# A change to a kernel

A Trainium2 kernel in raw Bass. Each change is traced through the code before it is run; then its result is given, and at the end why.

## The inputs

From the reference program:

~~~python
kernel_name = 'mk_lm_tower_d1_tok_ids768_r4_ff0b1b'
~~~

The reference program's inputs, by name, type and shape:

~~~text
x: int32 [8, 256]
L0_tok_emb: float32 [8000, 192]
L0_tok_Wq: float32 [192, 768]
L0_tok_bq: float32 [768]
L0_tok_Wk: float32 [192, 768]
L0_tok_bk: float32 [768]
L0_tok_Wv: float32 [192, 768]
L0_tok_bv: float32 [768]
L0_tok_Wo: float32 [768, 192]
L0_tok_bo: float32 [192]
L0_tok_W1: float32 [192, 768]
L0_tok_b1: float32 [768]
L0_tok_W2: float32 [768, 192]
L0_tok_b2: float32 [192]
L0_tok_ln1_w: float32 [256, 192]
L0_tok_ln1_b: float32 [256, 192]
L0_tok_ln2_w: float32 [256, 192]
L0_tok_ln2_b: float32 [256, 192]
L0_attn_qkv_w: float32 [576, 192]
L0_attn_qkv_b: float32 [576]
L0_attn_proj_w: float32 [192, 192]
L0_attn_proj_b: float32 [192]
L0_attn_q_norm_w: float32 [16]
L0_attn_k_norm_w: float32 [16]
L0_ffn_gamma_in: float32 [192]
L0_ffn_slots1: float32 [8, 16, 192]
L0_ffn_gamma2: float32 [8, 192]
L0_ffn_w_slot2: float32 [8, 192, 768]
L0_ffn_w1: float32 [8, 4, 192, 1024]
L0_ffn_b1: float32 [8, 4, 1024]
L0_ffn_w2: float32 [8, 4, 512, 192]
L0_ffn_b2: float32 [8, 4, 192]
~~~

## The kernel

This version passes the check below. Parts that the changes do not touch are left out, as marked.

~~~python
from contextlib import ExitStack
import numpy as np
import concourse.bass as bass
from concourse import mybir
ALU = mybir.AluOpType
ACT = mybir.ActivationFunctionType
AX = mybir.AxisListType
F32 = mybir.dt.float32
BF16 = mybir.dt.bfloat16
U32 = mybir.dt.uint32
P = 128
BATCH, SEQ, DIM = 8, 256, 192
HALF = DIM // 2
AUG = HALF + 1
TILES = BATCH * SEQ // P
TPS = SEQ // P
TOK_HID = 768
HC = TOK_HID // P
HEADS, HDIM = 12, 16
QUADS, QH = 3, 4
SUM = HDIM
GROUP = 64
GPS = SEQ // GROUP
NGROUPS = BATCH * GPS
E1, S1, E2 = 8, 16, 4
MEAN = 4
HID = 512
REST = DIM - P
BUFS = 8
SLOT_BUFS = 3
NX = 4
EARLY = 4
ROWS = 4
W = 2
WIDE = 4
STEPS = BATCH // W
ROOT = float(DIM) ** 0.5
MASKED = -1.0e30
BIASED_OPERANDS = ("proj_t",)
# ... lines 40 to 46 stand in the diff
    pos = np.arange(SEQ, dtype=np.float32)[:, None]
    i = np.arange(DIM, dtype=np.float32)[None, :]
    ang = pos / np.power(np.float32(10000.0), i / np.float32(DIM))
    return np.where((np.arange(DIM) % 2 == 0)[None, :], np.sin(ang), np.cos(ang)).astype(np.float32)
class Shared:
    def __init__(self):
        self.t = {}
        self.own, self.before = [], []
        self.own_scope, self.before_scope = ExitStack(), ExitStack()
    def next_stage(self):
        self.before_scope.close()
        self.before, self.before_scope = self.own, self.own_scope
        self.own, self.own_scope = [], ExitStack()
    def stage_semaphore(self, semaphore):
        s = self.own_scope.enter_context(semaphore)
        self.own.append(s)
        return s
    def clear_before(self, sp):
        for s in self.before:
            sp.sem_clear(s)
def keep_busy(nc, g, bank, count):
    for _ in range(count):
        nc.tensor.matmul(g.ps[bank][:, 0:P], g.ident[:, :], g.ident[:, :], start=True, stop=True)
def token_mixer(nc, g):
    g.next_stage()
    with ExitStack() as ctx:
        def sb(name, shape, dt=F32):
            return [ctx.enter_context(nc.sbuf_tensor(f"{name}{s}", shape, dt)) for s in range(WIDE)]
        sem = lambda name: g.stage_semaphore(nc.semaphore(name))
        placed = sb("placed", [P, TPS, DIM])
        y = sb("y", [P, TPS, DIM])
        key_t = sb("key_t", [AUG, 2, SEQ])
        value = sb("value", [P, TPS, DIM])
        prob = sb("prob", [P, TPS, SEQ])
        prob_t = sb("prob_t", [P, TPS, SEQ])
        neg_max = sb("neg_max", [P, TPS])
        row_sum = sb("row_sum", [P, TPS])
        inv_sum = sb("inv_sum", [P, TPS])
        f_out = sb("f_out", [P, TPS, DIM])
        bn = sb("bn", [P, TPS, 6])
        one = lambda name, shape: ctx.enter_context(nc.sbuf_tensor(name, shape, F32))
        wq_t = one("wq_t", [P, HC, DIM + 1])
        wk_t = one("wk_t", [P, HC, DIM + 1])
        wv_t = one("wv_t", [P, HC, DIM + 1])
        w1_t = one("w1_t", [P, HC, DIM + 1])
        wo = one("wo", [P, HC, DIM])
        w2 = one("w2", [P, HC, DIM])
        tail_bias = one("tail_bias", [1, 2, DIM])
        last_row = one("last_row", [1, AUG])
        slots_raw = one("slots_raw", [P, DIM])
        slots_two = one("slots_two", [P, 2 * DIM])
        slots_sq = one("slots_sq", [P, DIM])
        slots_ss = one("slots_ss", [P, 1])
        slots_ln = one("slots_ln", [P, 1])
        slots_rn = one("slots_rn", [P, 1])
        stat = one("stat", [P, WIDE, 2])
        mean_sq = one("mean_sq", [P, WIDE])
        neg_var = one("neg_var", [P, WIDE])
        log_var = one("log_var", [P, WIDE])
        rstd = one("rstd", [P, WIDE])
        tok = {n: sem("tok_" + n) for n in (
            "placed", "turned", "turned_kept", "keys", "keys_kept", "values", "values_kept", "scores",
            "maxed", "exped", "inverted", "probs_turned", "probs_kept", "mixed", "added", "stats1",
            "stats2", "squared", "stats3", "stats_summed", "stats_kept", "var_ready", "logged", "rooted",
            "weighted", "normed", "fed", "gelued", "weight_made", "preset",
            "qk_preset", "zero_summed")}
        loaded_qk = [sem(f"loaded_qk{half}") for half in range(2)]
        loaded_vo, loaded_mlp = sem("loaded_vo"), sem("loaded_mlp")
        loaded_bias, loaded_slots, loaded_pos, loaded_ln = (
            sem("loaded_" + n) for n in ("bias", "slots", "pos", "ln"))
        zeroed, row_set, folded, fold_kept = sem("zeroed"), sem("row_set"), sem("folded"), sem("fold_kept")
# ... lines 118 to 123 stand in the diff
            return WIDE * (2 * i + which) + s + 1
        def norms(i, which):
            return 2 * i + which + 1
        STAT_BANK = g.ps[7]
        FOLDS = ((0, 1), (2, 3), (0, 2))
        HALVES = (slice(0, HC // 2), slice(HC // 2, HC))
        block = ctx.enter_context(nc.Block())
        def norm_stats_pe(pe, i, which):
            pe.wait_ge(tok["stats3"], norms(i, which))
            nc.tensor.matmul(STAT_BANK[:, 0:2 * WIDE], g.mean_all[:, :],
                             stat[:, :, :].rearrange("p s k -> p (s k)"), start=True, stop=True
                             ).then_inc(tok["stats_summed"], 1)
        @block.sync
        def _(sp):
            sp.dma_start(g.ids[:, :], g.d["ids"]).then_inc(g.ids_loaded, 16)
            for half, part in enumerate(HALVES):
                sp.dma_start(wq_t[:, part, :], g.d["wq_t"][:, part, :]).then_inc(loaded_qk[half], 16)
# ... lines 141 to 148 stand in the diff
                sp.dma_start(g.t[name], g.d[name]).then_inc(loaded_ln, 16)
# ... lines 150 to 156 stand in the diff
            nc.gpsimd.memset(g.ident[:, :], 0.0).then_inc(ident_zeroed, 1)
            pool.wait_ge(ident_zeroed, 1)
            nc.gpsimd.affine_select(out=g.ident[:, :], in_=g.ident[:, :], compare_op=ALU.not_equal, fill=1.0,
                                    base=0, pattern=[[-1, P]], channel_multiplier=1).then_inc(g.ident_made, 1)
            pool.wait_ge(g.ids_loaded, 16)
            for t in range(TILES):
                arrived = g.gathered[t // TPS] if t < WIDE * TPS else g.gathered_rest
                pool.indirect_dma_start(g.h[:, t, :], None, g.d["emb"],
                                        bass.IndirectOffsetOnAxis(ap=g.ids[:, t:t + 1], axis=0)
                                        ).then_inc(arrived, 16)
            nc.gpsimd.memset(g.average[:, :], 1.0 / MEAN).then_inc(masks_zeroed, 1)
            nc.gpsimd.memset(g.block_mask[:, :], 0.0).then_inc(masks_zeroed, 1)
            pool.wait_ge(masks_zeroed, 2)
            nc.gpsimd.affine_select(out=g.average[:, :], in_=g.average[:, :], compare_op=ALU.is_ge, fill=0.0,
                                    base=0, pattern=[[-MEAN, P // MEAN]], channel_multiplier=1
                                    ).then_inc(masks_zeroed, 1)
            nc.gpsimd.affine_select(out=g.block_mask[:, :], in_=g.block_mask[:, :], compare_op=ALU.is_ge,
                                    fill=MASKED, base=0, pattern=[[-S1, E1], [0, S1]], channel_multiplier=1
                                    ).then_inc(masks_zeroed, 1)
            pool.wait_ge(masks_zeroed, 4)
            nc.gpsimd.affine_select(out=g.average[:, :], in_=g.average[:, :], compare_op=ALU.is_ge, fill=0.0,
                                    base=MEAN - 1, pattern=[[MEAN, P // MEAN]], channel_multiplier=-1
                                    ).then_inc(g.masks_made, 1)
# ... lines 180 to 197 stand in the diff
            for s in range(2):
                nc.gpsimd.memset(g.val[s][:, :, :, SUM:SUM + 1], 1.0).then_inc(tok["preset"], 1)
            pool.wait_ge(tok["preset"], 4)
            for s in range(2):
                nc.gpsimd.memset(g.qk[s][:, :, HDIM:], 0.0).then_inc(tok["qk_preset"], 1)
            pool.wait_ge(tok["qk_preset"], 2)
            for s in range(2):
# ... lines 205 to 210 stand in the diff
                    nc.gpsimd.tensor_tensor(placed[s][:, :, :], g.h[:, ds(TPS * (WIDE * i + s), TPS), :],
                                            g.t["pos"], ALU.add).then_inc(tok["placed"], 1)
# ... lines 213 to 218 stand in the diff
            def fold_qk():
                for half in range(2):
                    pe.wait_ge(loaded_qk[half], 32)
                    for c in range(2):
                        for j in range(HC // 2 * half, HC // 2 * (half + 1)):
                            last = nc.tensor.matmul(g.ps[FOLDS[0][c]][0:AUG, 0:DIM + 1],
                                                    wk_t[:, j, c * HALF:c * HALF + AUG], wq_t[:, j, :],
                                                    start=(j == 0), stop=(j == HC - 1))
                        if half:
                            last.then_inc(folded, 1)
            def fold(n, c):
                lhs, rhs, loaded = ((wv_t, wo, loaded_vo), (w1_t, w2, loaded_mlp))[n - 1]
                pe.wait_ge(loaded, 32)
                bank = g.ps[FOLDS[n][c]]
                if n == 2:
                    pe.wait_ge(tok["probs_kept"], FOLDS[n][c] // 2 + 1)
                for j in range(HC):
                    last = nc.tensor.matmul(bank[0:AUG, 0:DIM], lhs[:, j, c * HALF:c * HALF + AUG], rhs[:, j, :],
                                            start=(j == 0), stop=(j == HC - 1 and c == 0))
                if c:
                    pe.wait_ge(zeroed, 1)
                    pe.wait_ge(row_set, 1)
                    pe.wait_ge(loaded_bias, 16)
                    last = nc.tensor.matmul(bank[0:AUG, 0:DIM], last_row[:, :], tail_bias[:, n - 1, :],
                                            start=False, stop=True)
                last.then_inc(folded, 1)
            def turn_slots():
                pe.wait_ge(slots_normed, 2)
                pe.wait_ge(tok["probs_kept"], 3)
                for c in range(3):
                    last = nc.tensor.transpose(g.ps[4][:, c * P:(c + 1) * P], slots_two[:, c * P:(c + 1) * P],
                                               g.ident[:, :])
                last.then_inc(slots_turned, 1)
            def turn(i, s):
                pe.wait_ge(tok["placed"], at(i, s))
                if i:
                    pe.wait_ge(tok["gelued"], WIDE * (i - 1) + s + 1)
                elif s < 2:
                    pe.wait_ge(fold_kept, 2 * s + 1)
                for c in range(2):
                    for t in range(TPS):
                        last = nc.tensor.transpose(
                            g.ps[2 * s][0:HALF, c * SEQ + t * P:c * SEQ + (t + 1) * P],
                            placed[s][:, t, c * HALF:(c + 1) * HALF], g.ident[:, :])
                last.then_inc(tok["turned"], 1)
            def keys(i, s):
                pe.wait_ge(tok["turned_kept"], nth(i, s, 0))
                if i:
                    pe.wait_ge(tok["stats_kept"], 2 * i)
                elif s < 2:
                    pe.wait_ge(fold_kept, 2 * (s + 1))
                for a in range(2):
# ... lines 271 to 356 left out
            turn(0, 2)
            keys(0, 0)
            keys(0, 1)
            turn(0, 3)
            keys(0, 2)
            keys(0, 3)
            for i in range(BATCH // WIDE):
                body(i, more=i + 1 < BATCH // WIDE)
        @block.scalar
        def _(act):
            for half, part in enumerate(HALVES):
                act.dma_start(wk_t[:, part, :], g.d["wk_t"][:, part, :]).then_inc(loaded_qk[half], 16)
            act.dma_start(wo[:, :, :], g.d["wo"]).then_inc(loaded_vo, 16)
            act.wait_ge(g.consts_set, 2)
            def slot_norms():
                act.wait_ge(loaded_slots, 16)
                nc.scalar.activation(slots_sq[:, :], slots_raw[:, :], ACT.Square,
                                     accum_out=slots_ss[:, :]).then_inc(slots_squared, 1)
                act.wait_ge(slots_squared, 1)
                nc.scalar.activation(slots_ln[:, :], slots_ss[:, :], ACT.Ln, bias=g.eps6[:, :]
                                     ).then_inc(slots_logged, 1)
                act.wait_ge(slots_logged, 1)
                nc.scalar.activation(slots_rn[:, :], slots_ln[:, :], ACT.Exp, scale=-0.5).then_inc(slots_rooted, 1)
            def keep_fold(c):
                act.wait_ge(folded, 4 + c + 1)
                nc.scalar.copy(g.mlp_fold[:, c, :], g.ps[FOLDS[2][c]][0:AUG, 0:DIM]).then_inc(fold_kept, 1)
            def keep_slots():
                act.wait_ge(slots_turned, 1)
                nc.scalar.copy(g.phi_t[:, :, :], g.ps[4][:, 0:3 * P].rearrange("p (c n) -> p c n", c=3)
                               ).then_inc(phi_kept, 1)
            def turned_copy(i, s, which, bank):
                act.wait_ge(tok["turned"], nth(i, s, which))
                nc.scalar.copy(g.xt[s][0:HALF, :, :], g.ps[bank][0:HALF, :].rearrange("p (c n) -> p c n", c=2)
                               ).then_inc(tok["turned_kept"], 1)
            def root(i, which):
                n = norms(i, which)
                act.wait_ge(tok["var_ready"], n)
                nc.scalar.activation(log_var[:, :], neg_var[:, :], ACT.Ln, bias=g.eps5[:, :], scale=-1.0
                                     ).then_inc(tok["logged"], 1)
                act.wait_ge(tok["logged"], n)
                nc.scalar.activation(rstd[:, :], log_var[:, :], ACT.Exp, scale=-0.5).then_inc(tok["rooted"], 1)
            nc.scalar.preload_act_table_set(EXP_LN)
            def body(i, more):
                for s in range(WIDE):
                    act.wait_ge(tok["values"], at(i, s))
                    nc.scalar.copy(value[s][:, :, :],
                                   g.ps[2 * s][:, 0:TPS * DIM].rearrange("p (t n) -> p t n", t=TPS)
                                   ).then_inc(tok["values_kept"], 1)
                for s in range(WIDE):
                    act.wait_ge(tok["maxed"], at(i, s))
                    for t in range(TPS):
                        nc.scalar.activation(prob[s][:, t, :], g.ps[2 * s + 1][:, t * SEQ:(t + 1) * SEQ], ACT.Exp,
# ... lines 409 to 415 stand in the diff
                if i == 0:
                    keep_fold(1)
                    keep_slots()
                for s in range(WIDE):
                    turned_copy(i, s, 1, 2 * s + 1)
                for s in range(WIDE):
                    act.wait_ge(tok["fed"], at(i, s))
                    nc.scalar.activation(f_out[s][:, :, :],
                                         g.ps[2 * s][:, 0:TPS * DIM].rearrange("p (t n) -> p t n", t=TPS),
                                         ACT.Gelu).then_inc(tok["gelued"], 1)
                nc.scalar.preload_act_table_set(EXP_LN)
                if more:
                    for s in range(WIDE):
                        turned_copy(i + 1, s, 0, 2 * s)
# ... lines 430 to 435 stand in the diff
        def _(dve):
            nc.vector.memset(g.eps6[:, :], 1e-6)
            nc.vector.memset(g.eps5[:, :], 1e-5)
            nc.vector.memset(g.eps_norms[:, :], 1e-11 / DIM)
            nc.vector.memset(g.eps_dim[:, :], 1e-6 / DIM)
            nc.vector.memset(g.rms_eps[:, :], 1e-6).then_inc(g.consts_set, 1)
            nc.vector.memset(last_row[:, :], 0.0).then_inc(zeroed, 1)
            nc.vector.memset(g.mean_all[:, :], 1.0 / P).then_inc(g.consts_set, 1)
            dve.wait_ge(zeroed, 1)
            nc.vector.memset(last_row[:, HALF:AUG], 1.0).then_inc(row_set, 1)
            for s in range(WIDE):
                nc.vector.memset(g.xt[s][HALF:AUG, :, :], 1.0).then_inc(g.ones_set, 1)
            def keep_fold(n, c):
                dve.wait_ge(folded, 2 * n + c + 1)
                fold = (g.qk_fold, g.vo_fold)[n]
                nc.vector.tensor_copy(fold[:, c, :], g.ps[FOLDS[n][c]][0:AUG, 0:fold.shape[2]]).then_inc(fold_kept, 1)
            def place(s):
                dve.wait_ge(g.gathered[s], 16 * TPS)
                if s == 0:
                    dve.wait_ge(loaded_pos, 16)
                nc.vector.tensor_tensor(placed[s][:, :, :], g.h[:, s * TPS:(s + 1) * TPS, :], g.t["pos"], ALU.add
                                        ).then_inc(tok["placed"], 1)
            def scale_slots():
                dve.wait_ge(slots_rooted, 1)
                for c in range(2):
                    nc.vector.tensor_scalar(slots_two[:, c * DIM:(c + 1) * DIM], slots_raw[:, :], slots_rn[:, :],
                                            ROOT, ALU.mult, ALU.mult).then_inc(slots_normed, 1)
            def added(i, which, s):
                return 3 * WIDE * i + (2 * WIDE + s + 1 if which else 2 * (s + 1))
            def sums(s, added):
                dve.wait_ge(tok["added"], added)
                for t in range(TPS):
                    nc.vector.bn_stats(bn[s][:, t, :], y[s][:, t, :]).then_inc(tok["stats1"], 1)
            def stats(i, which):
                for s in range(WIDE):
                    dve.wait_ge(tok["stats1"], 2 * nth(i, s, which))
                    nc.vector.bn_aggr(stat[:, s, :], bn[s][:, :, :]).then_inc(tok["stats2"], 1)
                dve.wait_ge(tok["stats2"], WIDE * norms(i, which))
                nc.vector.tensor_tensor(mean_sq[:, :], stat[:, :, 0], stat[:, :, 0], ALU.mult
                                        ).then_inc(tok["squared"], 1)
                dve.wait_ge(tok["squared"], 2 * norms(i, which) - 1)
                nc.vector.tensor_tensor(stat[:, :, 1], stat[:, :, 1], mean_sq[:, :], ALU.add
                                        ).then_inc(tok["stats3"], 1)
            def norm(i, which, weight, bias, out):
                n = norms(i, which)
                dve.wait_ge(tok["stats_summed"], n)
                nc.vector.tensor_copy(stat[:, :, :], STAT_BANK[:, 0:2 * WIDE].rearrange("p (s k) -> p s k", k=2)
                                      ).then_inc(tok["stats_kept"], 1)
                dve.wait_ge(tok["stats_kept"], n)
                nc.vector.tensor_tensor(mean_sq[:, :], stat[:, :, 0], stat[:, :, 0], ALU.mult
                                        ).then_inc(tok["squared"], 1)
                dve.wait_ge(tok["squared"], 2 * n)
                nc.vector.tensor_tensor(neg_var[:, :], mean_sq[:, :], stat[:, :, 1], ALU.subtract
                                        ).then_inc(tok["var_ready"], 1)
                for s in range(WIDE + 1):
                    if s < WIDE:
                        nc.vector.scalar_tensor_tensor(out=y[s][:, :, :], in0=y[s][:, :, :],
                                                       scalar=stat[:, s, 0:1], in1=weight,
                                                       op0=ALU.subtract, op1=ALU.mult).then_inc(tok["weighted"], 1)
                    if s == 1:
                        dve.wait_ge(tok["rooted"], n)
                    if s:
                        dve.wait_ge(tok["weighted"], nth(i, s - 1, which))
                        nc.vector.scalar_tensor_tensor(out=out(s - 1), in0=y[s - 1][:, :, :],
                                                       scalar=rstd[:, s - 1:s], in1=bias, op0=ALU.mult, op1=ALU.add
                                                       ).then_inc(tok["normed"], 1)
            keep_fold(0, 0)
            place(0)
            keep_fold(0, 1)
            place(1)
            keep_fold(1, 0)
            place(2)
            keep_fold(1, 1)
            place(3)
            for i in range(BATCH // WIDE):
                for s in range(WIDE):
                    dve.wait_ge(tok["keys"], at(i, s))
# ... lines 513 to 518 stand in the diff
                                            g.ps[2 * s + 1][:, :].rearrange("p (t n) -> p t n", t=TPS),
                                            AX.X, ALU.max, negate=True).then_inc(tok["maxed"], 1)
                for s in range(WIDE):
                    dve.wait_ge(tok["probs_turned"], at(i, s))
                    nc.vector.tensor_copy(prob_t[s][:, :, :],
                                          g.ps[2 * s][:, :].rearrange("p (m n) -> p m n", m=TPS)
                                          ).then_inc(tok["probs_kept"], 1)
# ... lines 526 to 533 stand in the diff
                    dve.wait_ge(tok["mixed"], at(i, s))
                    dve.wait_ge(tok["inverted"], at(i, s))
                    for t in range(TPS):
                        nc.vector.scalar_tensor_tensor(
                            out=y[s][:, t, :], in0=g.ps[2 * s + 1][:, t * DIM:(t + 1) * DIM],
                            scalar=inv_sum[s][:, t:t + 1], in1=placed[s][:, t, :], op0=ALU.mult, op1=ALU.add
                            ).then_inc(tok["added"], 1)
                sums(WIDE - 1, added(i, 0, WIDE - 1))
                stats(i, 0)
                if i == 0:
                    dve.wait_ge(loaded_ln, 16 * 4)
                norm(i, 0, g.t["ln_w1"], g.t["ln_b1"], lambda s: y[s][:, :, :])
                for s in range(WIDE):
                    dve.wait_ge(tok["gelued"], at(i, s))
                    nc.vector.tensor_tensor(y[s][:, :, :], y[s][:, :, :], f_out[s][:, :, :], ALU.add
                                            ).then_inc(tok["added"], 1)
                    if s:
                        sums(s - 1, added(i, 1, s - 1))
                sums(WIDE - 1, added(i, 1, WIDE - 1))
                stats(i, 1)
                norm(i, 1, g.t["ln_w2"], g.t["ln_b2"],
                     lambda s: g.h[:, ds(TPS * (WIDE * i + s), TPS), :])
def attention(nc, g):
    g.next_stage()
    QK = 2 * TPS * HEADS
    with ExitStack() as ctx:
        sb = lambda name, shape, dt=F32: ctx.enter_context(nc.sbuf_tensor(name, shape, dt))
        sem = lambda name: g.stage_semaphore(nc.semaphore("att_" + name))
        val, weight = g.val, g.qk_weight
        bn = sb("att_bn", [P, TPS, 6])
        mv = sb("att_mv", [P, TPS, 2])
        log_v = sb("att_log", [P, TPS])
        rstd = sb("att_rstd", [P, TPS])
        x = sb("att_x", [P, TPS * DIM])
        x_t = sb("att_x_t", [P, 3, P])
        sq = sb("att_sq", [P, TPS, 2 * DIM])
        ss = sb("att_ss", [P, QK])
        log_s = sb("att_log_s", [P, QK])
        rms = sb("att_rms", [P, QK])
        prob = [sb(f"att_prob{u}", [P, 2, TPS, SEQ]) for u in range(2)]
        out_t = sb("att_out_t", [P, QUADS, SEQ])
        out_bn = sb("att_out_bn", [P, TILES, 6])
        out_log = sb("att_out_log", [P, TILES])
        inv = sb("att_inv", [P, TPS, HEADS])
        mixed = sb("att_mixed", [P, TPS, HEADS, HDIM])
        mixed_t = g.xt[2]
        S = {n: sem(n) for n in (
            "ones_set", "stats", "mean_var", "logged", "rooted", "normed", "x_turned", "x_kept", "qk_made",
            "squared", "qk_kept", "summed", "rms_logged", "rms_rooted", "first_scaled", "first_weighted",
            "scaled", "weighted", "v_made", "v_kept", "filled", "fill_kept_s", "fill_kept_v",
            "max_scored", "maxed", "max_turned", "max_kept", "scored", "half_exped", "exped", "mixed", "out_kept",
            "out_turned", "inverted", "divided", "mixed_turned", "mixed_kept", "projected", "added",
            "out_stats", "out_mean_var", "out_logged", "out_rooted", "out_centred", "tokens_made")}
# ... lines 587 to 590 left out
        def heads(n, t, w):
            return g.qk[n % 2][:, (2 * t + w) * HEADS:(2 * t + w + 1) * HEADS, 0:HDIM]
        def both(n, t):
            return g.qk[n % 2][:, 2 * t * HEADS:2 * (t + 1) * HEADS, 0:HDIM]
# ... lines 595 to 601 left out
        def _(pe):
# ... lines 603 to 614 left out
            def features(cols, half):
                for t in range(TPS):
                    if half:
                        rows = slice(t * GROUP, (t + 1) * GROUP)
                        last = nc.tensor.matmul(g.ps[FRONT[t]][:, 0:cols.stop - cols.start], x_t[rows, 1, :],
                                                g.t["qkv_w"][rows, 1, cols], start=False, stop=True)
                    else:
                        last = nc.tensor.matmul(g.ps[FRONT[t]][:, 0:cols.stop - cols.start], x_t[:, 2 * t, :],
                                                g.t["qkv_w"][:, 2 * t, cols], start=True, stop=False)
# ... lines 624 to 653 left out
            def scores_and_maxima(score, best):
# ... lines 655 to 671 left out
                for half in range(TPS):
                    if best:
                        for hh in range(2):
                            row = 32 * (2 * bu + hh)
                            last_best = nc.tensor.matmul(
                                g.ps[MAXES[hh]][:, half * SEQ:(half + 1) * SEQ],
                                g.qk_t[bn_ % 2][row:row + HDIM, bq, 0, half * P:(half + 1) * P],
                                g.qk_t[bn_ % 2][row:row + HDIM, bq, 1, :], start=True, stop=True)
                    if score:
                        for hh in range(2):
                            row = 32 * (2 * u + hh)
                            last_score = nc.tensor.matmul(
                                g.ps[SCORES[hh]][:, half * SEQ:(half + 1) * SEQ],
                                g.qk_t[n % 2][row:row + HDIM + 1, q, 1, half * P:(half + 1) * P],
                                g.qk_t[n % 2][row:row + HDIM + 1, q, 0, :], start=True, stop=True)
# ... lines 687 to 791 left out
            pe.wait_ge(g.qkv_bias_set, 32)
# ... lines 793 to 821 left out
        def _(act):
# ... lines 823 to 832 left out
            def keep_qk(n):
# ... lines 834 to 839 left out
                for t in range(TPS):
                    nc.scalar.copy(both(n, t), g.ps[FRONT[t]][:, 0:2 * DIM].rearrange("p (h d) -> p h d", d=HDIM)
                                   ).then_inc(S["qk_kept"], 1)
            def root_rms(n):
# ... lines 844 to 846 left out
                nc.scalar.activation(log_s[:, :], ss[:, :], ACT.Ln, scale=1.0 / HDIM, bias=g.rms_eps[:, :]
# ... lines 848 to 850 left out
            def keep_v(n):
                act.wait_ge(S["v_made"], n + 1)
                nc.scalar.copy(val[n % 2][:, :, :, 0:HDIM],
                               g.psum[:, FRONT[0]:FRONT[1] + 1, 0:DIM].rearrange("p t (h d) -> p t h d", d=HDIM)
# ... lines 855 to 933 left out
        def _(dve):
# ... lines 935 to 942 left out
            def norm(n):
# ... lines 944 to 946 left out
                for t in range(TPS):
                    nc.vector.tensor_scalar(x[:, t * DIM:(t + 1) * DIM - 1], g.h[:, TPS * n + t, 0:DIM - 1],
                                            mv[:, t, 0:1], rstd[:, t:t + 1], ALU.subtract, ALU.mult
                                            ).then_inc(S["normed"], 1)
            def sum_squares(n):
# ... lines 952 to 954 left out
                nc.vector.tensor_reduce(ss[:, :], sq[:, :, :].rearrange("p t (g d) -> p (t g) d", d=HDIM),
                                        AX.X, ALU.add).then_inc(S["summed"], 1)
            def first_scale():
                dve.wait_ge(S["rms_rooted"], 1)
                dve.wait_ge(S["qk_kept"], TPS)
                for t in range(TPS):
                    r = rms[:, t * 2 * HEADS:(t + 1) * 2 * HEADS]
                    nc.vector.tensor_tensor(both(0, t), both(0, t),
                                            r.unsqueeze(2).broadcast_to((P, 2 * HEADS, HDIM)), ALU.mult
                                            ).then_inc(S["first_scaled"], 1)
                for t in range(TPS):
                    dve.wait_ge(S["first_scaled"], t + 1)
                    nc.vector.tensor_tensor(heads(0, t, 0), heads(0, t, 0),
                                            weight[:, :].unsqueeze(1).broadcast_to((P, HEADS, HDIM)), ALU.mult
# ... lines 969 to 973 left out
            def row_max(n, q, u):
                dve.wait_ge(S["max_scored"], 2 * (QUADS * n + q) + u + 1)
                first = QH * q + 2 * u
                to = g.qk[n % 2][:, :, HDIM].rearrange("p (t w h) -> p w h t", t=TPS, w=2)[:, 0, first:first + 2, :]
# ... lines 978 to 982 left out
            def divide(n):
# ... lines 984 to 991 left out
                nc.vector.tensor_tensor(mixed[:, :, :, :], by_head[:, :, :, 0:HDIM],
                                        inv[:, :, :].unsqueeze(3).broadcast_to((P, TPS, HEADS, HDIM)), ALU.mult
# ... lines 994 to 1047 left out
        def _(pool):
# ... lines 1049 to 1053 left out
            def make_tokens(n):
# ... lines 1055 to 1057 left out
                for t in range(TPS):
                    col = n * TPS + t
                    nc.gpsimd.tensor_scalar(g.centred[n % 2][:, t, :], g.h[:, col, :], g.out_mv[:, col, 0:1],
                                            g.out_factor[:, col:col + 1], ALU.subtract, ALU.mult
                                            ).then_inc(S["out_centred"], 1)
                pool.wait_ge(S["out_centred"], TPS * (n + 1))
                nc.gpsimd.tensor_tensor(g.tokens[n][:, 1:1 + TPS * DIM].rearrange("p (t d) -> p t d", t=TPS),
                                        g.centred[n % 2][:, :, :],
                                        g.t["gamma_in"].unsqueeze(1).broadcast_to((P, TPS, DIM)), ALU.mult
                                        ).then_inc(S["tokens_made"], 1)
            for n in range(1, BATCH):
                pool.wait_ge(S["rms_rooted"], n + 1)
                pool.wait_ge(S["qk_kept"], 2 * n + 2)
                for t in range(TPS):
                    r = rms[:, t * 2 * HEADS:(t + 1) * 2 * HEADS]
                    nc.gpsimd.tensor_tensor(both(n, t), both(n, t),
                                            r.unsqueeze(2).broadcast_to((P, 2 * HEADS, HDIM)), ALU.mult
                                            ).then_inc(S["scaled"], 1)
                for t in range(TPS):
                    pool.wait_ge(S["scaled"], 2 * (n - 1) + t + 1)
                    nc.gpsimd.tensor_tensor(heads(n, t, 0), heads(n, t, 0),
                                            weight[:, :].unsqueeze(1).broadcast_to((P, HEADS, HDIM)), ALU.mult
# ... lines 1080 to 1082 left out
def first_slots(nc, g):
    g.next_stage()
    with ExitStack() as ctx:
        def sb(name, shape, count):
            return [ctx.enter_context(nc.sbuf_tensor(f"fs_{name}{s}", shape, F32)) for s in range(count)]
        sem = lambda name: g.stage_semaphore(nc.semaphore("fs_" + name))
        one = lambda name, shape: ctx.enter_context(nc.sbuf_tensor("fs_" + name, shape, F32))
# ... lines 1090 to 1105 left out
        S = {n: sem(n) for n in (
# ... lines 1107 to 1123 left out
        def _(pe):
# ... lines 1125 to 1166 left out
            def make_slots(n):
# ... lines 1168 to 1170 left out
                for t in range(TPS):
                    for half in range(2):
                        rows = slice(GROUP * half, GROUP * (half + 1))
# ... lines 1174 to 1217 left out
        def _(act):
# ... lines 1219 to 1225 left out
            def disp_exp(n):
# ... lines 1227 to 1229 left out
                for gr in range(GPS):
                    t, half = gr // 2, gr % 2
                    nc.scalar.activation(disp_t[n % 2][:, gr * GROUP:(gr + 1) * GROUP],
                                         g.ps[LOGITS(n)[t]][:, half * GROUP:(half + 1) * GROUP], ACT.Exp,
# ... lines 1234 to 1276 left out
        def _(dve):
# ... lines 1278 to 1297 left out
            def norm_slots(n):
                dve.wait_ge(S["slot_rooted"], n + 1)
                for gr in range(GPS):
                    nc.vector.scalar_tensor_tensor(
                        out=g.yn[:, n * GPS + gr, :], in0=slots_of(gr), scalar=slot_fac[:, n, gr:gr + 1],
                        in1=g.t["gamma2"], op0=ALU.mult, op1=ALU.mult).then_inc(S["slots_normed"], 1)
# ... lines 1304 to 1332 left out
        def _(pool):
            def make_x(n):
# ... lines 1335 to 1337 left out
                for t in range(TPS):
                    col = n * TPS + t
                    nc.gpsimd.tensor_scalar(centred[n % 2][:, t, :], g.h[:, col, :], mv[:, col, 0:1],
                                            factor[:, col:col + 1], ALU.subtract, ALU.mult
# ... lines 1342 to 1344 left out
                nc.gpsimd.tensor_tensor(x[n % NX][:, 1:1 + TPS * DIM].rearrange("p (t d) -> p t d", t=TPS),
                                        centred[n % 2][:, :, :],
                                        g.t["gamma_in"].unsqueeze(1).broadcast_to((P, TPS, DIM)), ALU.mult
                                        ).then_inc(S["weighted"], 1)
            def scale_comb(n):
                pool.wait_ge(S["inverted"], n + 1)
                nc.gpsimd.tensor_tensor(comb[n % NC][:, :, :], comb[n % NC][:, :, :],
                                        comb_inv[:, n, :].unsqueeze(2).broadcast_to((P, TPS, P)), ALU.mult
# ... lines 1353 to 1363 left out
def second_slots(nc, g):
    g.next_stage()
    with ExitStack() as ctx:
        def sb(name, shape, count):
            return [ctx.enter_context(nc.sbuf_tensor(f"ss_{name}{s}", shape, F32)) for s in range(count)]
        sem = lambda name: g.stage_semaphore(nc.semaphore("ss_" + name))
        one = lambda name: ctx.enter_context(nc.sbuf_tensor("ss_" + name, [P, E1, E2], F32))
# ... lines 1371 to 1373 left out
        S = {n: sem(n) for n in ("made", "squared", "logged", "rooted", "normed", "turned", "kept_v", "kept_s")}
# ... lines 1375 to 1446 left out
        def _(dve):
            def norm(k):
# ... lines 1449 to 1451 left out
                nc.vector.tensor_tensor(
# ... lines 1453 to 1455 left out
                    ALU.mult).then_inc(S["normed"], 1)
# ... lines 1457 to 1465 left out
def second_dispatch(nc, g):
    g.next_stage()
    with ExitStack() as ctx:
        def sb(name, shape, dt=F32):
            return [ctx.enter_context(nc.sbuf_tensor(f"sd_{name}{s}", shape, dt)) for s in range(W)]
        sem = lambda name: g.stage_semaphore(nc.semaphore("sd_" + name))
        one = lambda name: ctx.enter_context(nc.sbuf_tensor("sd_" + name, [P, BATCH, GPS], F32))
# ... lines 1473 to 1480 left out
        S = {n: sem(n) for n in (
# ... lines 1482 to 1492 left out
        def _(pe):
# ... lines 1494 to 1531 left out
            def make_weights(n):
# ... lines 1533 to 1535 left out
                for gr in range(GPS):
                    last = nc.tensor.matmul(
                        g.ps[WEIGHTS][:, gr * GROUP:(gr + 1) * GROUP], comb[n % W][:, gr, :],
                        g.comb_t[:, n * SEQ + gr * GROUP:n * SEQ + (gr + 1) * GROUP], start=True, stop=True)
# ... lines 1540 to 1620 left out
        def _(dve):
# ... lines 1622 to 1647 left out
            def dispatch(n):
# ... lines 1649 to 1651 left out
                nc.vector.tensor_tensor(disp_t[n % W][:, :, :], disp_t[n % W][:, :, :],
                                        inv_col[:, n, :].unsqueeze(2).broadcast_to((P, GPS, P)), ALU.mult
# ... lines 1654 to 1675 left out
        def _(pool):
            for n in range(BATCH):
                pool.wait_ge(S["row_inverted"], n + 1)
                part = g.comb_t[:, n * SEQ:(n + 1) * SEQ].rearrange("p (g n) -> p g n", g=GPS)
                nc.gpsimd.tensor_tensor(part, part, inv_row[:, n, :].unsqueeze(2).broadcast_to((P, GPS, GROUP)),
                                        ALU.mult).then_inc(S["comb_scaled"], 1)
def experts(nc, g):
# ... lines 1683 to 1685 left out
    with ExitStack() as ctx:
        def sb(name, shape, dt=F32):
            return [ctx.enter_context(nc.sbuf_tensor(f"ex_{name}{u}", shape, dt)) for u in range(2)]
        sem = lambda name: g.stage_semaphore(nc.semaphore("ex_" + name))
# ... lines 1690 to 1694 left out
        S = {n: sem(n) for n in ("begun", "hidden", "gelued", "acted", "made", "kept", "mixed", "added")}
        moved, stored = sem("moved"), sem("stored")
        LAST = N - E2
        by_bank = tuple(range(BATCH))
        written = [sem(f"written{u}") for u in range(ROWS)]
        gathered = sem("gathered")
# ... lines 1701 to 1729 left out
        def _(pe):
# ... lines 1731 to 1763 left out
            def mix(n, moving, first):
                for gr in range(GPS):
                    r0, t = GROUP * (gr % 2), gr // 2
                    cols = slice(n * SEQ + gr * GROUP, n * SEQ + (gr + 1) * GROUP)
                    last = nc.tensor.matmul(g.ps[n][r0:r0 + GROUP, t * DIM:(t + 1) * DIM], g.mix_t[:, cols], moving(gr),
# ... lines 1769 to 1810 left out
        def _(dve):
            def activate(n):
                if n >= 2:
                    dve.wait_ge(S["made"], n - 1)
                for j in range(HB):
                    dve.wait_ge(S["gelued"], HB * n + j + 1)
                    nc.vector.scalar_tensor_tensor(
                        out=act_t[n % 2][:, j * P:(j + 1) * P], in0=value_bank(n)[:, j * P:(j + 1) * P],
                        scalar=g.t["b1"][:, n, j:j + 1], in1=gelu[n % 2][:, j * P:(j + 1) * P],
                        op0=ALU.add, op1=ALU.mult).then_inc(S["acted"], 1)
# ... lines 1821 to 1844 left out
def tower(nc, d, out):
    g = Shared()
    g.d, g.out = d, out
    with ExitStack() as ctx:
        sb = lambda name, shape, dt=F32: ctx.enter_context(nc.sbuf_tensor(name, shape, dt))
        sem = lambda name: ctx.enter_context(nc.semaphore(name))
# ... lines 1851 to 1864 left out
        g.w1_loaded = [sem(f"w1_loaded{b}") for b in range(BUFS)]
        g.w2_loaded = [sem(f"w2_loaded{b}") for b in range(BUFS)]
        g.scratch = nc.dram_tensor("rows_scratch", (E1, E2, P, DIM), F32, kind="Internal").ap()
        g.ids_loaded, g.operands_loaded = sem("ids_loaded"), sem("operands_loaded")
        g.gathered, g.gathered_rest = [sem(f"gathered{s}") for s in range(WIDE)], sem("gathered_rest")
        g.ident_made, g.masks_made, g.consts_set = sem("ident_made"), sem("masks_made"), sem("consts_set")
        g.qkv_bias_set = sem("qkv_bias_set")
        g.ones_set = sem("ones_set")
# ... lines 1873 to 1876 left out
        operands(ctx, MOE_OPERANDS)
        with ExitStack() as front:
            fsb = lambda name, shape, dt=F32: front.enter_context(nc.sbuf_tensor(name, shape, dt))
            for name, cols in zip(BIASED_OPERANDS, (DIM,)):
                g.t[name] = fsb(name + "_sb", [AUG, 2, cols])
            operands(front, MIXER_OPERANDS)
            operands(front, FRONT_OPERANDS)
# ... lines 1884 to 1892 left out
            g.qk_weight = fsb("qk_weight", [P, HDIM])
# ... lines 1894 to 1897 left out
        g.w_slot2_loaded = [sem(f"w_slot2_loaded{s}") for s in range(SLOT_BUFS)]
# ... lines 1899 to 1908 left out
def layouts(inputs):
# ... lines 1910 to 1922 left out
    d = {
# ... lines 1924 to 1935 left out
        "qkv_w": c(np.stack([wq[:P], cat([wq[P:], wq[:REST]], 0), wq[REST:]], 1)),
        "qkv_last": c(np.broadcast_to(wq[DIM - 1], (P, 3 * DIM))), "qkv_bias": c(f("L0_attn_qkv_b")[None]),
        "proj_t": halves(f("L0_attn_proj_w").T), "proj_t_bias": c(f("L0_attn_proj_b")[None]),
        "qk_weights": c(np.broadcast_to(np.stack([f("L0_attn_q_norm_w"), f("L0_attn_k_norm_w")]), (P, 2, HDIM))),
        "gamma_in": c(np.broadcast_to(f("L0_ffn_gamma_in"), (P, DIM))),
        "slots1": c(f("L0_ffn_slots1").reshape(P, DIM)),
# ... lines 1942 to 1961 left out
~~~

## The check

Each version is built for the chip and then run in the instruction-level simulator with its race detector on. The run must end, and the outputs must be finite and agree with the reference within bounds. A version can fail by a data race, a semaphore race, a deadlock, NaN or inf, wrong values, a read of memory that it has not written, or a refusal by the build. The simulator fills memory that was never written with NaN and refuses most reads of bytes that still belong to an earlier tile. The race detector takes semaphore waits and drains, with what follows from them, as order. Queue order serves between TensorE's matmuls and transposes, except in the row-tile case below; on another engine it does not order a compute instruction's write after an earlier compute instruction's read, whatever the distance. It also counts as data races, when nothing orders them, two engines on one PSUM bank and 32-partition quadrant, reads included; two matmuls from different row tiles of one tiling mode into one bank and quadrant; and two Pool instructions in which different Q7 cores both read or both write the same 16 partitions, the cores being counted from each operand's start partition. A wait on an engine's compute instruction covers its earlier compute instructions. Most reads of SBUF or PSUM bytes last written under another tensor's name are refused, padding included.

## Change 1, to the kernel above

~~~diff
--- before.py
+++ after.py
@@ -40,7 +40,7 @@
 MIXER_OPERANDS = ("pos", "ln_w1", "ln_b1", "ln_w2", "ln_b2")
 FRONT_OPERANDS = ("qk_weights", "qkv_last", "qkv_w")
 MOE_OPERANDS = ("gamma_in", "gamma2", "b2", "b1")
-N_OPERANDS = 2 * len(BIASED_OPERANDS) + len(FRONT_OPERANDS) + len(MOE_OPERANDS)
+N_OPERANDS = 2 * len(BIASED_OPERANDS) + len(MOE_OPERANDS)
 ds = bass.ds
 EXP_LN = "natural_log_exp_and_others"
 def pos_encoding():
@@ -118,6 +118,7 @@
         slots_squared, slots_logged, slots_rooted, slots_normed, slots_turned, phi_kept = (
             sem("slots_" + n) for n in ("squared", "logged", "rooted", "normed", "turned", "phi_kept"))
         ident_zeroed, masks_zeroed = sem("ident_zeroed"), sem("masks_zeroed")
+        front_loaded = sem("front_loaded")
         def at(i, s, per=1, n=1):
             return (WIDE * i + s) * per + n
         def nth(i, s, which):
@@ -141,8 +142,10 @@
             sp.dma_start(g.t["pos"], g.d["pos"]).then_inc(loaded_pos, 16)
             sp.dma_start(wv_t[:, :, :], g.d["wv_t"]).then_inc(loaded_vo, 16)
             sp.dma_start(tail_bias[:, :, :], g.d["tail_bias"]).then_inc(loaded_bias, 16)
+            sp.dma_start(slots_raw[:, :], g.d["slots1"]).then_inc(loaded_slots, 16)
             sp.wait_ge(tok["keys"], WIDE)
-            sp.dma_start(slots_raw[:, :], g.d["slots1"]).then_inc(loaded_slots, 16)
+            for name in FRONT_OPERANDS:
+                sp.dma_start(g.t[name], g.d[name]).then_inc(front_loaded, 16)
             sp.dma_start(w1_t[:, :, :], g.d["w1_t"]).then_inc(loaded_mlp, 16)
             sp.dma_start(w2[:, :, :], g.d["w2"]).then_inc(loaded_mlp, 16)
             for name in ("ln_w1", "ln_b1", "ln_w2", "ln_b2"):
@@ -150,7 +153,7 @@
             for name in BIASED_OPERANDS:
                 sp.dma_start(g.t[name][0:HALF, :, :], g.d[name]).then_inc(g.operands_loaded, 16)
                 sp.dma_start(g.t[name][HALF:AUG, 1, :], g.d[name + "_bias"]).then_inc(g.operands_loaded, 16)
-            for name in FRONT_OPERANDS + MOE_OPERANDS:
+            for name in MOE_OPERANDS:
                 sp.dma_start(g.t[name], g.d[name]).then_inc(g.operands_loaded, 16)
         @block.gpsimd
         def _(pool):
@@ -180,18 +183,6 @@
             nc.gpsimd.affine_select(out=g.block_mask[:, :], in_=g.block_mask[:, :], compare_op=ALU.is_ge,
                                     fill=MASKED, base=S1 - 1, pattern=[[S1, E1], [0, S1]],
                                     channel_multiplier=-1).then_inc(g.masks_made, 1)
-            pool.wait_ge(g.operands_loaded, 16 * N_OPERANDS)
-            for c in range(3):
-                nc.gpsimd.tensor_tensor(g.t["qkv_w"][:, c, :], g.t["qkv_w"][:, c, :], g.t["qkv_last"], ALU.subtract
-                                        ).then_inc(tok["zero_summed"], 1)
-            pool.wait_ge(tok["zero_summed"], 3)
-            for row, c in ((GROUP - 1, 1), (P - 1, 2)):
-                pool.dma_start(g.t["qkv_w"][row:row + 1, c, :], g.d["qkv_bias"]).then_inc(g.qkv_bias_set, 16)
-            nc.gpsimd.tensor_tensor(g.qk_weight[:, :], g.t["qk_weights"][:, 0, :], g.t["qk_weights"][:, 1, :],
-                                    ALU.mult).then_inc(tok["weight_made"], 1)
-            pool.wait_ge(tok["weight_made"], 1)
-            nc.gpsimd.tensor_scalar(g.qk_weight[:, :], g.qk_weight[:, :], float(HDIM) ** -0.5, None, ALU.mult
-                                    ).then_inc(tok["weight_made"], 1)
             for s in range(2):
                 nc.gpsimd.memset(g.val[s][:, :, :, HDIM:], 0.0).then_inc(tok["preset"], 1)
             pool.wait_ge(tok["preset"], 2)
@@ -205,6 +196,18 @@
                 of_keys = g.qk[s][:, :, SUM:SUM + 1].rearrange("p (t w h) d -> p t w h d", t=TPS, w=2)[:, :, 1]
                 nc.gpsimd.memset(of_keys, 1.0).then_inc(tok["qk_preset"], 1)
             pool.wait_ge(tok["qk_preset"], 4)
+            pool.wait_ge(front_loaded, 16 * len(FRONT_OPERANDS))
+            for c in range(3):
+                nc.gpsimd.tensor_tensor(g.t["qkv_w"][:, c, :], g.t["qkv_w"][:, c, :], g.t["qkv_last"], ALU.subtract
+                                        ).then_inc(tok["zero_summed"], 1)
+            pool.wait_ge(tok["zero_summed"], 3)
+            for row, c in ((GROUP - 1, 1), (P - 1, 2)):
+                pool.dma_start(g.t["qkv_w"][row:row + 1, c, :], g.d["qkv_bias"]).then_inc(g.qkv_bias_set, 16)
+            nc.gpsimd.tensor_tensor(g.qk_weight[:, :], g.t["qk_weights"][:, 0, :], g.t["qk_weights"][:, 1, :],
+                                    ALU.mult).then_inc(tok["weight_made"], 1)
+            pool.wait_ge(tok["weight_made"], 1)
+            nc.gpsimd.tensor_scalar(g.qk_weight[:, :], g.qk_weight[:, :], float(HDIM) ** -0.5, None, ALU.mult
+                                    ).then_inc(tok["weight_made"], 1)
             def place(i):
                 for s in range(WIDE):
                     pool.wait_ge(tok["added"], 3 * WIDE * (i - 1) + 2 * (s + 1))
@@ -213,6 +216,7 @@
             pool.wait_ge(g.gathered_rest, 16 * (TILES - WIDE * TPS))
             for i in range(1, BATCH // WIDE):
                 place(i)
+            pool.wait_ge(g.operands_loaded, 16 * N_OPERANDS)
         @block.tensor
         def _(pe):
             pe.wait_ge(g.consts_set, 2)
@@ -409,7 +413,6 @@
                                              bias=neg_max[s][:, t:t + 1], accum_out=row_sum[s][:, t:t + 1]
                                              ).then_inc(tok["exped"], 1)
                 if i == 0:
-                    slot_norms()
                     keep_fold(0)
                 root(i, 0)
                 nc.scalar.preload_act_table_set("gelu_and_others")
@@ -430,6 +433,7 @@
                 root(i, 1)
             for s in range(WIDE):
                 turned_copy(0, s, 0, 2 * s)
+            slot_norms()
             for i in range(BATCH // WIDE):
                 body(i, more=i + 1 < BATCH // WIDE)
         @block.vector
@@ -513,6 +517,8 @@
                     nc.vector.tensor_copy(key_t[s][:, :, :],
                                           g.ps[2 * s + 1][0:AUG, :].rearrange("p (c n) -> p c n", c=2)
                                           ).then_inc(tok["keys_kept"], 1)
+                if i == 0:
+                    scale_slots()
                 for s in range(WIDE):
                     dve.wait_ge(tok["scores"], at(i, s))
                     nc.vector.tensor_reduce(neg_max[s][:, :],
@@ -526,8 +532,6 @@
                     nc.vector.reciprocal(inv_sum[s][:, :], row_sum[s][:, :]).then_inc(tok["inverted"], 1)
                 if i:
                     dve.wait_ge(tok["normed"], 2 * WIDE * i)
-                else:
-                    scale_slots()
                 for s in range(WIDE):
                     if s:
                         sums(s - 1, added(i, 0, s - 1))
~~~

### Trace

1. Hunks in order.
- `N_OPERANDS` drops `len(FRONT_OPERANDS)`.
- A stage semaphore `front_loaded` is added.
- The SP queue loads `slots_raw` before `wait_ge(tok["keys"], WIDE)`. After that wait it loads the three front operands on `front_loaded`.
- The late operand loop keeps only `MOE_OPERANDS`.
- Pool's work on `qkv_w` and `qk_weight` moves behind the `g.val` and `g.qk` presets, with a new wait.
- Pool ends with the `operands_loaded` wait.
- ACT runs `slot_norms()` before `body(0)`.
- DVE runs `scale_slots()` after the i=0 key copies instead of after the reciprocals.

2. Do the counts agree? `N_OPERANDS` was 2+3+4 = 9 and is now 2+4 = 6. SP increments `operands_loaded` twice for `proj_t` and four times for MOE, giving 96 = 16*6. `front_loaded` gets three increments, and Pool waits for 48. The Trainium skill's DMA page warns that when DMAs in flight share one semaphore, an intermediate value does not tell which bytes have landed. Both waits here ask for the full total, so every transfer has landed.

3. Can Pool touch front data early? The tensor `qkv_w` is written by SP's DMA under its own name. The three subtractions follow `wait_ge(front_loaded, 48)`, as do the reads of `qkv_last` and `qk_weights`. The bias DMAs into row 63 of chunk 1 and row 127 of chunk 2 follow `zero_summed` >= 3. The second `qk_weight` operation follows `weight_made` >= 1. All these Pool compute operands are SBUF and start at partition 0, so each Q7 core keeps its own partitions.

4. Do the earlier presets lose an order? They write `g.val` and `g.qk`, for which no DMA was being awaited. Their internal waits stay at `preset` 2 and 4, and `qk_preset` 2 and 4. The new neighbours before them are the mask `affine_select` instructions on other tensors. No operand is shared.

5. Did the removed early wait protect `place(1)`, which reads `g.t["pos"]` on Pool? For i=1, s=0 it waits `added` >= 2; for s=3, `added` >= 8. DVE produces these after its own `wait_ge(loaded_pos, 16)` in `place(0)`, so the order carries over. `g.h` is covered by `gathered_rest`. The overwrite of `placed[s]` still follows the two additions that read it. No gap appears.

6. Does Pool's front wait close a cycle? SP waits for `keys` >= 4. PE's keys need DVE's placements and folds, ACT's turned copies, and gathers that Pool issued before any new wait. The last Pool wait needs SP DMAs that have no further wait in the printed lines. No cycle.

7. Can ACT stall in `slot_norms()`? It waits `loaded_slots` >= 16, and that DMA is now issued before SP's `keys` wait. Its place is after `turned_copy(0, 0..3)`, so keys proceed regardless. `eps6` is covered by `consts_set` >= 2. The EXP_LN preload stands ahead, and no Gelu load lies between. Square, Ln and Exp ran under that same set before the move. The chain `slots_squared`, `slots_logged`, `slots_rooted` waits at 1 each time.

8. Can DVE stall in `scale_slots()`? It needs `slots_rooted` >= 1. ACT reaches that after PE turns s=3, which needs `place(3)`, an earlier DVE instruction. DVE then does `neg_max`, and ACT's `values` copies need only PE. Progress holds. DVE's read of `slots_raw` is ordered through ACT's DMA wait.

9. The signal `slots_normed` now comes earlier, so it no longer covers DVE's `probs_kept` copies or the reciprocals. Does `turn_slots` overwrite bank 4 too soon? It separately has `pe.wait_ge(tok["probs_kept"], 3)`, and s=2 reads `g.ps[4]` as the third copy. `fold(2, 0)` and `fold(2, 1)` wait for 1 and 2, for banks 0 and 2. DVE's additions wait `inverted` themselves. Bank 4 is therefore safe. The PE lines placing `turn_slots`, and the later wait on `phi_kept`, are left out; ACT's `keep_slots` has not moved.

10. Does removing `slot_norms()` from `body(0)` expose an ACT buffer? Apart from reading `eps6`, it touched only its own `slots_*` tensors. `keep_fold(0)` waits `folded` >= 5 itself, and `root(0, 0)` waits `var_ready` >= 1.

11. Are stage ends sound? `front_loaded` is fully awaited by Pool before its block ends, and becomes one more member of `g.own` for `clear_before`. `loaded_slots` is awaited by ACT. MOE and projection data are awaited by Pool's final line, before the next stage. The printed mixer names make about 53 semaphores; with the printed attention and global names the total stays below the 256 on the core, of which some are reserved.

12. Forecast: every moved access keeps a direct or carried wait. The riskiest is the transpose into bank 4 after the earlier `slots_normed`, closed by `probs_kept` >= 3. Left-out PE lines leave a small doubt. A pass is expected.

Verdict before the run: it passes the check (chance of passing: 91 in 100).

### Result

The version passed the check.

## Why change 1 passed

A near version failed with a data race:

~~~text
RaceCondition: Single-core race (core 0)
READ(proj_t_sb) without proper synchronization with prior op WRITE(proj_t_sb) that updates operands_loaded to 16, but this READ only waited on operands_loaded >= 0. The prior op is SDMA packets on HWDGE queue of SP (qSPDynamicHW) engines 0,1,2,3,4,5,6,7,8,9,10,11,12,13,14,15 (#16 on engine 0).
Prior Instruction I-69 :  SP DMACopy out=[dt.float32@proj_t_sb_set:[[384, 96], [1, 384]]] in=[dt.float32@in_proj_t_set:[[384, 96], [1, 384]]] queue=qSPDynamicHW mode=Copy oob_is_err=True cce_op=AluOpType.bypass single_packet=False ant_dge_precooked=True  update:S[operands_loaded]+=16
[cut]
~~~

From that version to this one:

~~~diff
--- before.py
+++ after.py
@@ -217,4 +217,5 @@
             for i in range(1, BATCH // WIDE):
                 place(i)
+            pool.wait_ge(g.operands_loaded, 16 * N_OPERANDS)
         @block.tensor
         def _(pe):
~~~

The easiest thing to lose was a wait that served tensors other than those it stood beside. In the old kernel, `pool.wait_ge(g.operands_loaded, 16 * N_OPERANDS)` preceded the `qkv_w` subtractions. It also covered `proj_t` and the MOE operands, which later stages use.

The change gives the three front operands `front_loaded`, and Pool waits for 48 before touching them. The six remaining transfers (two for `proj_t`, four for `MOE_OPERANDS`) raise `operands_loaded` to 96. Pool waits for that 96 after the last `place(i)`, so its mixer block cannot end before they land. Stages after the block then follow those writes; this is inferred from the code and from the two runs.

The near version differs only by that line. Its message names I-69, the SP DMA writing the 96-partition part of `proj_t_sb`, and a read that "only waited on operands_loaded >= 0". The reading instruction is cut; it is likely the attention projection.

The deciding rule is the Trainium skill's DMA page: data has landed only once the full semaphore increment has arrived. The message shows the checker demanding such a wait. The moved slot work keeps its own waits: `loaded_slots`, `slots_rooted`, and `probs_kept` >= 3 before the transposes into `g.ps[4]`.

The trace in hindsight. Step 11 decided it: "MOE and projection data are awaited by Pool's final line, before the next stage." Step 2 supplied its count, 16*6 = 96, and the near run confirms that the line is needed. Step 12 ranked the bank 4 transposes as riskiest, while the near run exposed the stage-end wait.

Step 9 rested partly on left-out PE lines, the place of `turn_slots` and the wait on `phi_kept`. Step 11 took the order at the block's end as given. The pass settles both doubts for the simulator; a chip run is not run.

To carry over. When a semaphore wait is moved or split, list every transfer the old wait covered and check that each, including those first read in a later stage, still has a wait for its full count before that read.
